# A change to a kernel

A Trainium2 kernel in raw Bass. Each change is traced through the code before it is run; then its result is given, and at the end why.

## The reference

~~~python
import numpy as np
import jax
import jax.numpy as jnp
def _softmax(x, axis=-1):
    return jax.nn.softmax(x, axis=axis)
def _gelu(x):
    return jax.nn.gelu(x, approximate=True)
def _silu(x):
    return jax.nn.silu(x)
def _sigmoid(x):
    return jax.nn.sigmoid(x)
def _layernorm(x, axis=-1, eps=1e-05):
    m = jnp.mean(x, axis=axis, keepdims=True)
    v = jnp.var(x, axis=axis, keepdims=True)
    return (x - m) / jnp.sqrt(v + eps)
def _scatter_add(tgt, idx, src, axis=0):
    return tgt.at[idx].add(src)
def _segment_sum(src, seg, n):
    return jax.ops.segment_sum(src, seg, n)
kernel_name = 'mk_adj_preln_d1_adj_r2_30725a'
def setup_inputs(seed: int=0):
    np.random.seed(seed)
    _w = jnp.asarray
    def _rec_inputs():
        import jax
        import jax.numpy as jnp
        _gk = jax.random.key(seed)
        x = -0.0005207 + 1.001 * jax.random.normal(jax.random.fold_in(_gk, 1), (8192, 128), jnp.float32)
        _a = jax.random.bernoulli(jax.random.fold_in(_gk, 2), 0.00195312, (8192, 8192))
        _a = jnp.logical_or(_a, jnp.swapaxes(_a, -1, -2))
        _a = jnp.logical_or(_a, jnp.eye(8192, dtype=bool))
        _af = _a.astype(jnp.float32)
        _af = _af * jax.random.uniform(jax.random.fold_in(_gk, 3), (8192, 8192), jnp.float32, 0.05, 1)
        adj = _af
        return (x, adj)
    x, adj = _rec_inputs()
    def _L0_gnn_setup():
        import jax, jax.numpy as jnp
        import numpy as np
        ALPHA = 0.1
        N, F = (8192, 128)
        key = jax.random.key(seed)
        k1, k2, k3 = jax.random.split(key, 3)
        x = jax.random.normal(k1, (N, F), dtype=jnp.float32)
        adj = jax.random.uniform(k2, (N, N), dtype=jnp.float32)
        h = jax.random.normal(k3, (N, F), dtype=jnp.float32)
        return {'x': x, 'adj': adj, 'h': h}
    _L0_gnn_all = _L0_gnn_setup()
    _L0_gnn_in = {k: v for k, v in _L0_gnn_all.items() if k in ('h',)}
    del _L0_gnn_all
    return {'x': x, 'adj': adj, 'L0_gnn_h': _L0_gnn_in['h']}
def reference(x, adj, L0_gnn_h):
    import jax
    import jax.numpy as jnp
    def _L0_gnn_ref(x, adj, h):
        import jax, jax.numpy as jnp
        import numpy as np
        ALPHA = 0.1
        N, F = (8192, 128)
        return (1.0 - ALPHA) * (adj @ x) + ALPHA * h
    h = jnp.maximum(_layernorm(x, axis=-1), 0.0)
    x = x + _L0_gnn_ref(h, adj, L0_gnn_h)
    return x
_drawn_inputs = setup_inputs
def setup_inputs(seed=0):
    import zlib
    import numpy as np
    out = dict(_drawn_inputs(seed))
    spreads = {}
    factors = {'L0_gnn_h': 3.787}
    for name, (base, spread) in spreads.items():
        noise = np.random.default_rng([zlib.crc32(name.encode()), seed]).standard_normal(out[name].shape)
        drawn = base * np.exp(spread * noise) if base else spread * noise
        out[name] = jnp.asarray(drawn.astype(out[name].dtype))
    for name, factor in factors.items():
        out[name] = (out[name] * factor).astype(out[name].dtype)
    return out
~~~

## The kernel

This version passes the check below.

~~~python
from contextlib import ExitStack
import concourse.bass as bass
from concourse import mybir
N, F = 8192, 128
P = 128
BLOCKS = N // P
SEG = 512
CHUNKS = N // SEG
QUAD = 4
PIECE = QUAD * SEG
ALPHA = 0.1
EPS = 1e-5
WIDE = 8
QUADS = WIDE // QUAD
WIDE_PIECES = BLOCKS * QUADS
TALL_PIECES = BLOCKS // QUAD
PIECES = WIDE_PIECES + (CHUNKS - WIDE) * TALL_PIECES
RAW_SLOTS, SPLIT_SLOTS = 8, 3
RING = 3
PARTS = {0: 4, 1: 4, 2: 2, 3: 2, 4: 2, 5: 2}
PART_SEMS = sum(PARTS.values())
GROUP_SIZES = [1, 1, 2] + [4] * 15
GROUPS = [(sum(GROUP_SIZES[:g]), sum(GROUP_SIZES[:g + 1])) for g in range(len(GROUP_SIZES))]
GROUP_MAX = max(GROUP_SIZES)
FIRST_STEADY = 4
def steady(g):
    return GROUPS[g][0] * QUADS - 12
LOAD_X = {0: [0, 1], 1: [2], 2: [3]}
for _g in range(FIRST_STEADY, len(GROUPS)):
    LOAD_X.setdefault(steady(_g) - 1, []).append(_g)
FINISH = [(0, WIDE_PIECES), (1, WIDE_PIECES + 3)]
for _j in range(1, CHUNKS - WIDE):
    FINISH.append((WIDE + _j - 1, WIDE_PIECES + TALL_PIECES * _j + 1))
    if _j + 1 < WIDE:
        FINISH.append((_j + 1, WIDE_PIECES + TALL_PIECES * _j + 8))
FINISH.append((CHUNKS - 1, PIECES))
FINISH_AT = {at: n for n, (_, at) in enumerate(FINISH)}
TURN_OF = {c: n for n, (c, _) in enumerate(FINISH)}
WARM_UP = 9
def parts(q):
    n = PARTS.get(q, 1)
    width = PIECE // n
    return [(i, slice(i * width, (i + 1) * width)) for i in range(n)]
def parts_through(q, part=None):
    own = PARTS.get(q, 1) if part is None else part + 1
    return sum(PARTS.get(k, 1) for k in range(q)) + own
def part_of(q, seg):
    return seg * PARTS.get(q, 1) // QUAD
def group_of(block):
    return next(g for g, (a, b) in enumerate(GROUPS) if a <= block < b)
def pieces_of_chunk(c):
    if c < WIDE:
        return WIDE_PIECES - QUADS + c // QUAD + 1
    return WIDE_PIECES + (c - WIDE + 1) * TALL_PIECES
def build(nc, x, adj_wide, adj_tall, res, out):
    fp32, fp32r, bf16 = mybir.dt.float32, mybir.dt.float32r, mybir.dt.bfloat16
    ALU = mybir.AluOpType
    ACT = mybir.ActivationFunctionType
    ctx = ExitStack()
    with ctx:
        def sb(name, shape, dt=fp32):
            return ctx.enter_context(nc.sbuf_tensor(name, shape, dt))
        def sem(name):
            return ctx.enter_context(nc.semaphore(name))
        h_hi = sb("h_hi", [P, BLOCKS, F], fp32r)
        h_lo = sb("h_lo", [P, BLOCKS, F], fp32r)
        raw = sb("raw", [P, RAW_SLOTS, PIECE])
        a_hi = sb("a_hi", [P, SPLIT_SLOTS, PIECE], fp32r)
        a_lo = sb("a_lo", [P, SPLIT_SLOTS, PIECE], fp32r)
        x_sb = sb("x_sb", [P, RING, GROUP_MAX, F])
        h_full = sb("h_full", [P, RING, GROUP_MAX, F])
        res_sb = sb("res_sb", [P, 2, 2, SEG])
        residual = sb("residual", [P, SEG])
        finished = sb("finished", [P, 2, SEG])
        stats = sb("stats", [P, BLOCKS, 6])
        mean_var = sb("mean_var", [P, BLOCKS, 2])
        minus_mean = sb("minus_mean", [P, BLOCKS])
        var_eps = sb("var_eps", [P, BLOCKS])
        exponent = sb("exponent", [P, GROUP_MAX])
        rstd = sb("rstd", [P, BLOCKS])
        shift = sb("shift", [P, BLOCKS])
        warm = sb("warm", [P, SEG], bf16)
        acc = ctx.enter_context(nc.psum_tensor("acc", [P, WIDE, SEG], fp32))
        x_landed = [sem(f"x_landed{g}") for g in range(len(GROUPS))]
        part_landed = [sem(f"part_landed{i}") for i in range(PART_SEMS)]
        raw_landed = [sem(f"raw_landed{s}") for s in range(RAW_SLOTS)]
        res_landed = [sem(f"res_landed{s}") for s in range(2)]
        stored = [sem(f"stored{s}") for s in range(2)]
        warm_ready = sem("warm_ready")
        exponent_ready = sem("exponent_ready")
        stats_ready = sem("stats_ready")
        mean_var_ready = sem("mean_var_ready")
        var_eps_ready = sem("var_eps_ready")
        rstd_ready = sem("rstd_ready")
        scale_ready = sem("scale_ready")
        h_full_ready = sem("h_full_ready")
        h_hi_ready = sem("h_hi_ready")
        h_lo_ready = sem("h_lo_ready")
        first_hi_ready = sem("first_hi_ready")
        hi_ready = sem("hi_ready")
        lo_ready = sem("lo_ready")
        piece_used = sem("piece_used")
        residual_ready = sem("residual_ready")
        finished_ready = sem("finished_ready")
        def landed_turn(q):
            return sum(1 for k in range(q % RAW_SLOTS, q + 1, RAW_SLOTS) if k not in PARTS)
        block = ctx.enter_context(nc.Block())
        def wait_landed(engine, q, i):
            if q in PARTS:
                engine.wait_ge(part_landed[parts_through(q, i) - 1], 16)
            else:
                engine.wait_ge(raw_landed[q % RAW_SLOTS], 16 * landed_turn(q))
        def load_piece(sp, q, i, cols):
            source = (adj_wide[q // QUADS, q % QUADS, :, cols] if q < WIDE_PIECES else
                      adj_tall[(q - WIDE_PIECES) // TALL_PIECES, (q - WIDE_PIECES) % TALL_PIECES, :, cols])
            landed = part_landed[parts_through(q, i) - 1] if q in PARTS else raw_landed[q % RAW_SLOTS]
            sp.dma_start(raw[:, q % RAW_SLOTS, cols], source).then_inc(landed, 16)
        @block.sync
        def _(sp):
            def load_x(g):
                a, b = GROUPS[g]
                if g >= RING:
                    sp.wait_ge(h_full_ready, g - RING + 1)
                sp.dma_start(x_sb[:, g % RING, 0:b - a, :], x[:, a:b, :]).then_inc(x_landed[g], 16)
            def load_residual(n):
                if n >= 2:
                    sp.wait_ge(residual_ready, n - 1)
                sp.dma_start(res_sb[:, n % 2, :, :], res[FINISH[n][0], :, :, :]).then_inc(res_landed[n % 2], 16)
            def store(n):
                sp.wait_ge(finished_ready, n + 1)
                sp.dma_start(out[FINISH[n][0], :, :], finished[:, n % 2, :]).then_inc(stored[n % 2], 16)
            for q in range(PIECES):
                for g in LOAD_X.get(q, []):
                    load_x(g)
                if q >= RAW_SLOTS:
                    sp.wait_ge(lo_ready, parts_through(q - RAW_SLOTS))
                if q:
                    for i, cols in parts(q):
                        load_piece(sp, q, i, cols)
                if q in FINISH_AT:
                    load_residual(FINISH_AT[q])
                if q == PIECES - 8:
                    load_residual(len(FINISH) - 1)
                if q - 9 in FINISH_AT:
                    store(FINISH_AT[q - 9])
            last = len(FINISH) - 1
            sp.wait_ge(finished_ready, last + 1)
            sp.dma_start(out[FINISH[last][0], :, 0:SEG // 2],
                         finished[:, last % 2, 0:SEG // 2]).then_inc(stored[last % 2], 16)
            sp.wait_ge(finished_ready, last + 2)
            sp.dma_start(out[FINISH[last][0], :, SEG // 2:SEG],
                         finished[:, last % 2, SEG // 2:SEG]).then_inc(stored[last % 2], 16)
            sp.wait_ge(stored[(last + 1) % 2], 16 * ((last + 1) // 2))
            sp.wait_ge(stored[last % 2], 16 * (last // 2 + 2))
        @block.gpsimd
        def _(pool):
            nc.gpsimd.memset(warm[:, :], 0.0).then_inc(warm_ready, 1)
            nc.gpsimd.memset(exponent[:, :], -0.5).then_inc(exponent_ready, 1)
            pool.wait_ge(exponent_ready, 1)
            for g, (a, b) in enumerate(GROUPS):
                pool.wait_ge(mean_var_ready, g + 1)
                nc.gpsimd.tensor_scalar(var_eps[:, a:b], mean_var[:, a:b, 1], EPS, None,
                                        ALU.add).then_inc(var_eps_ready, 1)
                nc.gpsimd.tensor_scalar(minus_mean[:, a:b], mean_var[:, a:b, 0], -1.0, None, ALU.mult)
                pool.wait_ge(var_eps_ready, g + 1)
                nc.gpsimd.tensor_tensor(rstd[:, a:b], var_eps[:, a:b], exponent[:, 0:b - a],
                                        ALU.pow).then_inc(rstd_ready, 1)
                pool.wait_ge(rstd_ready, g + 1)
                nc.gpsimd.tensor_tensor(shift[:, a:b], minus_mean[:, a:b], rstd[:, a:b],
                                        ALU.mult).then_inc(scale_ready, 1)
        @block.scalar
        def _(act):
            def normalise(g, first, count):
                a, b = GROUPS[g]
                if first == 0:
                    act.wait_ge(scale_ready, g + 1)
                    if g >= RING:
                        act.wait_ge(h_lo_ready, g - RING + 1)
                for k in range(first, first + count):
                    last = nc.scalar.activation(h_full[:, g % RING, k, :], x_sb[:, g % RING, k, :], ACT.Relu,
                                                bias=shift[:, a + k:a + k + 1], scale=rstd[:, a + k:a + k + 1])
                if first + count == b - a:
                    last.then_inc(h_full_ready, 1)
            def high_h(g):
                a, b = GROUPS[g]
                act.wait_ge(h_full_ready, g + 1)
                nc.scalar.activation(h_hi[:, a:b, :], h_full[:, g % RING, 0:b - a, :],
                                     ACT.Copy).then_inc(h_hi_ready, 1)
            for i, cols in parts(0):
                load_piece(act, 0, i, cols)
            normalise(0, 0, 1)
            high_h(0)
            normalise(1, 0, 1)
            high_h(1)
            for q in range(1, PIECES):
                for i, cols in parts(q):
                    wait_landed(act, q, i)
                    if i == 0 and q >= SPLIT_SLOTS:
                        act.wait_ge(piece_used, q - SPLIT_SLOTS + 1)
                    nc.scalar.activation(a_hi[:, q % SPLIT_SLOTS, cols], raw[:, q % RAW_SLOTS, cols],
                                         ACT.Copy).then_inc(hi_ready, 1)
                if q == 1:
                    normalise(2, 0, 2)
                    high_h(2)
                if q == 5:
                    normalise(3, 0, 2)
                if q == 6:
                    normalise(3, 2, 2)
                    high_h(3)
                for g in range(FIRST_STEADY, len(GROUPS)):
                    if q == steady(g) + 8:
                        normalise(g, 0, 2)
                    if q == steady(g) + 9:
                        normalise(g, 2, 2)
                    if q == steady(g) + 10:
                        high_h(g)
        @block.vector
        def _(dve):
            summed = [0]
            def statistics(g, first, count):
                a, b = GROUPS[g]
                if first == 0:
                    dve.wait_ge(x_landed[g], 16)
                for k in range(first, first + count):
                    last = nc.vector.bn_stats(stats[:, a + k, :], x_sb[:, g % RING, k, :])
                if first + count == b - a:
                    last.then_inc(stats_ready, 1)
            def aggregate(g):
                a, b = GROUPS[g]
                dve.wait_ge(stats_ready, g + 1)
                for k in range(a, b):
                    last = nc.vector.bn_aggr(mean_var[:, k, :], stats[:, k, :])
                last.then_inc(mean_var_ready, 1)
            def low_h(g):
                a, b = GROUPS[g]
                dve.wait_ge(h_hi_ready, g + 1)
                nc.vector.tensor_tensor(h_lo[:, a:b, :], h_full[:, g % RING, 0:b - a, :],
                                        h_hi[:, a:b, :].bitcast(fp32), ALU.subtract).then_inc(h_lo_ready, 1)
            def low_a(q):
                for i, cols in parts(q):
                    if q == 0:
                        dve.wait_ge(first_hi_ready, i + 1)
                    else:
                        dve.wait_ge(hi_ready, parts_through(q, i) - PARTS[0])
                    if i == 0 and q >= SPLIT_SLOTS:
                        dve.wait_ge(piece_used, q - SPLIT_SLOTS + 1)
                    nc.vector.tensor_tensor(a_lo[:, q % SPLIT_SLOTS, cols], raw[:, q % RAW_SLOTS, cols],
                                            a_hi[:, q % SPLIT_SLOTS, cols].bitcast(fp32),
                                            ALU.subtract).then_inc(lo_ready, 1)
            def add_residual(n):
                if n:
                    dve.wait_ge(finished_ready, n)
                dve.wait_ge(res_landed[n % 2], 16 * (n // 2 + 1))
                nc.vector.scalar_tensor_tensor(out=residual[:, :], in0=res_sb[:, n % 2, 1, :], scalar=ALPHA,
                                               in1=res_sb[:, n % 2, 0, :], op0=ALU.mult,
                                               op1=ALU.add).then_inc(residual_ready, 1)
            def finish(n, cols):
                c = FINISH[n][0]
                if cols.start == 0:
                    dve.wait_ge(residual_ready, n + 1)
                    dve.wait_ge(piece_used, pieces_of_chunk(c))
                    if n >= 2:
                        dve.wait_ge(stored[n % 2], 16 * (n // 2))
                nc.vector.scalar_tensor_tensor(out=finished[:, n % 2, cols], in0=acc[:, c % WIDE, cols],
                                               scalar=1.0 - ALPHA, in1=residual[:, cols], op0=ALU.mult,
                                               op1=ALU.add).then_inc(finished_ready, 1)
            statistics(0, 0, 1)
            aggregate(0)
            statistics(1, 0, 1)
            aggregate(1)
            for i, cols in parts(0):
                wait_landed(dve, 0, i)
                nc.vector.tensor_copy(a_hi[:, 0, cols], raw[:, 0, cols]).then_inc(first_hi_ready, 1)
            low_h(0)
            for q in range(PIECES):
                low_a(q)
                if q == 0:
                    low_h(1)
                    statistics(2, 0, 2)
                    aggregate(2)
                if q == 2:
                    low_h(2)
                    statistics(3, 0, 2)
                if q == 3:
                    statistics(3, 2, 2)
                    aggregate(3)
                if q == 7:
                    low_h(3)
                for g in range(FIRST_STEADY, len(GROUPS)):
                    at = steady(g)
                    if at <= q < at + 4:
                        statistics(g, q - at, 1)
                    if q == at + 4:
                        aggregate(g)
                    if q == at + 11:
                        low_h(g)
                if q in FINISH_AT:
                    finish(FINISH_AT[q], slice(0, SEG))
                if q + 2 in FINISH_AT:
                    add_residual(FINISH_AT[q + 2])
            last = len(FINISH) - 1
            finish(last, slice(0, SEG // 2))
            finish(last, slice(SEG // 2, SEG))
        @block.tensor
        def _(pe):
            def wait_hi(q, i):
                if q == 0:
                    pe.wait_ge(first_hi_ready, i + 1)
                else:
                    pe.wait_ge(hi_ready, parts_through(q, i) - PARTS[0])
            pe.wait_ge(warm_ready, 1)
            for _ in range(WARM_UP):
                nc.tensor.matmul(acc[:, WIDE - 1, :], warm[:, 0:P], warm[:, :], start=True, stop=True)
            for q in range(WIDE_PIECES):
                k, quad = q // QUADS, q % QUADS
                slot, g = q % SPLIT_SLOTS, group_of(k)
                if k == GROUPS[g][0] and quad == 0:
                    pe.wait_ge(h_hi_ready, g + 1)
                for j in range(QUAD):
                    cols = slice(j * SEG, (j + 1) * SEG)
                    wait_hi(q, part_of(q, j))
                    nc.tensor.matmul(acc[:, quad * QUAD + j, :], h_hi[:, k, :], a_hi[:, slot, cols],
                                     start=(k == 0), stop=False)
                if k == GROUPS[g][0] and quad == 0:
                    pe.wait_ge(h_lo_ready, g + 1)
                for j in range(QUAD):
                    cols = slice(j * SEG, (j + 1) * SEG)
                    nc.tensor.matmul(acc[:, quad * QUAD + j, :], h_lo[:, k, :], a_hi[:, slot, cols],
                                     start=False, stop=False)
                for j in range(QUAD):
                    cols = slice(j * SEG, (j + 1) * SEG)
                    pe.wait_ge(lo_ready, parts_through(q, part_of(q, j)))
                    last = nc.tensor.matmul(acc[:, quad * QUAD + j, :], h_hi[:, k, :], a_lo[:, slot, cols],
                                            start=False, stop=(k == BLOCKS - 1))
                last.then_inc(piece_used, 1)
            for q in range(WIDE_PIECES, PIECES):
                c, p = WIDE + (q - WIDE_PIECES) // TALL_PIECES, (q - WIDE_PIECES) % TALL_PIECES
                slot, bank = q % SPLIT_SLOTS, acc[:, c % WIDE, :]
                if p == 0:
                    pe.wait_ge(finished_ready, TURN_OF[c % WIDE] + 1)
                wait_hi(q, 0)
                for b in range(QUAD):
                    k, cols = p * QUAD + b, slice(b * SEG, (b + 1) * SEG)
                    nc.tensor.matmul(bank, h_hi[:, k, :], a_hi[:, slot, cols], start=(k == 0), stop=False)
                    nc.tensor.matmul(bank, h_lo[:, k, :], a_hi[:, slot, cols], start=False, stop=False)
                pe.wait_ge(lo_ready, parts_through(q))
                for b in range(QUAD):
                    k, cols = p * QUAD + b, slice(b * SEG, (b + 1) * SEG)
                    last = nc.tensor.matmul(bank, h_hi[:, k, :], a_lo[:, slot, cols], start=False,
                                            stop=(k == BLOCKS - 1))
                last.then_inc(piece_used, 1)
def kernel(x, adj, L0_gnn_h):
    import numpy as np
    import concourse.bacc as bacc
    from concourse.bass_utils import run_bass_kernel_spmd
    x, adj, h0 = np.asarray(x), np.asarray(adj), np.asarray(L0_gnn_h)
    wide = WIDE * SEG
    adj_wide = np.ascontiguousarray(
        adj[:wide].reshape(QUADS, QUAD, SEG, BLOCKS, P).transpose(3, 0, 4, 1, 2)
    ).reshape(BLOCKS, QUADS, P, PIECE)
    adj_tall = np.ascontiguousarray(
        adj[wide:].reshape(CHUNKS - WIDE, SEG, TALL_PIECES, QUAD, P).transpose(0, 2, 4, 3, 1)
    ).reshape(CHUNKS - WIDE, TALL_PIECES, P, PIECE)
    x_t = x.reshape(CHUNKS, SEG, F).transpose(0, 2, 1)
    h0_t = h0.reshape(CHUNKS, SEG, F).transpose(0, 2, 1)
    arrays = {
        "x_dram": np.ascontiguousarray(x.reshape(BLOCKS, P, F).transpose(1, 0, 2)),
        "wide_dram": adj_wide,
        "tall_dram": adj_tall,
        "res_dram": np.ascontiguousarray(np.stack([x_t, h0_t], axis=2)),
    }
    nc = bacc.Bacc("TRN2", target_bir_lowering=False, num_devices=1)
    ins = [nc.dram_tensor(name, a.shape, mybir.dt.from_np(a.dtype), kind="ExternalInput").ap()
           for name, a in arrays.items()]
    out = nc.dram_tensor("out_dram", (CHUNKS, F, SEG), mybir.dt.float32, kind="ExternalOutput").ap()
    build(nc, *ins, out)
    result = run_bass_kernel_spmd(nc, [arrays], core_ids=[0]).results[0]["out_dram"]
    return np.ascontiguousarray(result.reshape(CHUNKS, F, SEG).transpose(0, 2, 1)).reshape(N, F)
~~~

## The check

Each version is built for the chip and then run in the instruction-level simulator with its race detector on. The run must end, and the outputs must be finite and agree with the reference within bounds. A version can fail by a data race, a semaphore race, a deadlock, NaN or inf, wrong values, a read of memory that it has not written, or a refusal by the build. The simulator fills memory that was never written with NaN and refuses most reads of bytes that still belong to an earlier tile.

## Change 1, to the kernel above

~~~diff
--- before.py
+++ after.py
@@ -15,19 +15,31 @@
 WIDE_PIECES = BLOCKS * QUADS
 TALL_PIECES = BLOCKS // QUAD
 PIECES = WIDE_PIECES + (CHUNKS - WIDE) * TALL_PIECES
-RAW_SLOTS, SPLIT_SLOTS = 8, 3
-RING = 3
-PARTS = {0: 4, 1: 4, 2: 2, 3: 2, 4: 2, 5: 2}
+NATIVE = QUADS
+RAW_SLOTS, SPLIT_SLOTS = 6, 3
+PARTS = {0: 4, 1: 4}
+PARTS.update({_q: 2 for _q in range(2, 10)})
 PART_SEMS = sum(PARTS.values())
-GROUP_SIZES = [1, 1, 2] + [4] * 15
-GROUPS = [(sum(GROUP_SIZES[:g]), sum(GROUP_SIZES[:g + 1])) for g in range(len(GROUP_SIZES))]
-GROUP_MAX = max(GROUP_SIZES)
-FIRST_STEADY = 4
-def steady(g):
-    return GROUPS[g][0] * QUADS - 12
-LOAD_X = {0: [0, 1], 1: [2], 2: [3]}
-for _g in range(FIRST_STEADY, len(GROUPS)):
-    LOAD_X.setdefault(steady(_g) - 1, []).append(_g)
+UNIT = 4
+UNITS = BLOCKS // UNIT
+X_RING, H_RING = 6, 4
+GROUPS = [(0, 1), (1, 4), (4, 8), (8, 12), (12, 16)] + [(_b, _b + 8) for _b in range(16, BLOCKS, 8)]
+STATS_AT, AGGREGATE_AT, SHIFT_AT, SCALE_AT, LOW_H_AT, LOAD_X_AT = {}, {}, {}, {}, {}, {}
+for _g, (_a, _b) in enumerate(GROUPS):
+    if _g < 3:
+        continue
+    _single = _b - _a == UNIT
+    _d = 5 if _g == 3 else 2 * _a - 12 if _single else 2 * _a - 19
+    for _k in range(_a, _b):
+        STATS_AT.setdefault(_d + _k - _a, []).append(_k)
+    _end = _d + _b - _a
+    AGGREGATE_AT[_end] = _g
+    SHIFT_AT[_end + 1] = _g
+    for _u in range(_a // UNIT, _b // UNIT):
+        _s = _end + 3 + 2 * (_u - _a // UNIT)
+        SCALE_AT[_s], SCALE_AT[_s + 1] = (_u, 0), (_u, 1)
+        LOW_H_AT[_s + 2] = _u
+        LOAD_X_AT[_d - 1 + 4 * (_u - _a // UNIT)] = _u
 FINISH = [(0, WIDE_PIECES), (1, WIDE_PIECES + 3)]
 for _j in range(1, CHUNKS - WIDE):
     FINISH.append((WIDE + _j - 1, WIDE_PIECES + TALL_PIECES * _j + 1))
@@ -36,18 +48,23 @@
 FINISH.append((CHUNKS - 1, PIECES))
 FINISH_AT = {at: n for n, (_, at) in enumerate(FINISH)}
 TURN_OF = {c: n for n, (c, _) in enumerate(FINISH)}
-WARM_UP = 9
+RES_RING = 8
+RES_LOAD_AT, RES_SUM_AT = {}, {}
+for _n, (_, _at) in enumerate(FINISH):
+    RES_LOAD_AT[12 + 12 * _n if _n < RES_RING else _at - 5] = _n
+    RES_SUM_AT[20 + 12 * _n if _n < RES_RING else _at - 2] = _n
+WARM_UP = 12
 def parts(q):
     n = PARTS.get(q, 1)
     width = PIECE // n
     return [(i, slice(i * width, (i + 1) * width)) for i in range(n)]
-def parts_through(q, part=None):
-    own = PARTS.get(q, 1) if part is None else part + 1
-    return sum(PARTS.get(k, 1) for k in range(q)) + own
+def part_number(q, i):
+    return sum(PARTS.get(k, 1) for k in range(q)) + i
+def split_through(q, i=None):
+    own = PARTS.get(q, 1) if i is None else i + 1
+    return sum(PARTS.get(k, 1) for k in range(NATIVE, q)) + own
 def part_of(q, seg):
     return seg * PARTS.get(q, 1) // QUAD
-def group_of(block):
-    return next(g for g, (a, b) in enumerate(GROUPS) if a <= block < b)
 def pieces_of_chunk(c):
     if c < WIDE:
         return WIDE_PIECES - QUADS + c // QUAD + 1
@@ -67,24 +84,23 @@
         raw = sb("raw", [P, RAW_SLOTS, PIECE])
         a_hi = sb("a_hi", [P, SPLIT_SLOTS, PIECE], fp32r)
         a_lo = sb("a_lo", [P, SPLIT_SLOTS, PIECE], fp32r)
-        x_sb = sb("x_sb", [P, RING, GROUP_MAX, F])
-        h_full = sb("h_full", [P, RING, GROUP_MAX, F])
-        res_sb = sb("res_sb", [P, 2, 2, SEG])
-        residual = sb("residual", [P, SEG])
+        x_sb = sb("x_sb", [P, X_RING * UNIT, F])
+        h_full = sb("h_full", [P, H_RING * UNIT, F])
+        res_sb = sb("res_sb", [P, 2, SEG])
+        residual = sb("residual", [P, RES_RING, SEG])
         finished = sb("finished", [P, 2, SEG])
         stats = sb("stats", [P, BLOCKS, 6])
         mean_var = sb("mean_var", [P, BLOCKS, 2])
-        minus_mean = sb("minus_mean", [P, BLOCKS])
         var_eps = sb("var_eps", [P, BLOCKS])
-        exponent = sb("exponent", [P, GROUP_MAX])
+        exponent = sb("exponent", [P, 2 * UNIT])
         rstd = sb("rstd", [P, BLOCKS])
         shift = sb("shift", [P, BLOCKS])
         warm = sb("warm", [P, SEG], bf16)
         acc = ctx.enter_context(nc.psum_tensor("acc", [P, WIDE, SEG], fp32))
-        x_landed = [sem(f"x_landed{g}") for g in range(len(GROUPS))]
+        x_landed = [sem(f"x_landed{n}") for n in range(UNITS + 1)]
         part_landed = [sem(f"part_landed{i}") for i in range(PART_SEMS)]
         raw_landed = [sem(f"raw_landed{s}") for s in range(RAW_SLOTS)]
-        res_landed = [sem(f"res_landed{s}") for s in range(2)]
+        res_landed = sem("res_landed")
         stored = [sem(f"stored{s}") for s in range(2)]
         warm_ready = sem("warm_ready")
         exponent_ready = sem("exponent_ready")
@@ -92,11 +108,12 @@
         mean_var_ready = sem("mean_var_ready")
         var_eps_ready = sem("var_eps_ready")
         rstd_ready = sem("rstd_ready")
+        positive_ready = sem("positive_ready")
         scale_ready = sem("scale_ready")
+        first_h_ready = sem("first_h_ready")
         h_full_ready = sem("h_full_ready")
         h_hi_ready = sem("h_hi_ready")
         h_lo_ready = sem("h_lo_ready")
-        first_hi_ready = sem("first_hi_ready")
         hi_ready = sem("hi_ready")
         lo_ready = sem("lo_ready")
         piece_used = sem("piece_used")
@@ -104,45 +121,53 @@
         finished_ready = sem("finished_ready")
         def landed_turn(q):
             return sum(1 for k in range(q % RAW_SLOTS, q + 1, RAW_SLOTS) if k not in PARTS)
-        block = ctx.enter_context(nc.Block())
         def wait_landed(engine, q, i):
             if q in PARTS:
-                engine.wait_ge(part_landed[parts_through(q, i) - 1], 16)
+                engine.wait_ge(part_landed[part_number(q, i)], 16)
             else:
                 engine.wait_ge(raw_landed[q % RAW_SLOTS], 16 * landed_turn(q))
-        def load_piece(sp, q, i, cols):
-            source = (adj_wide[q // QUADS, q % QUADS, :, cols] if q < WIDE_PIECES else
-                      adj_tall[(q - WIDE_PIECES) // TALL_PIECES, (q - WIDE_PIECES) % TALL_PIECES, :, cols])
-            landed = part_landed[parts_through(q, i) - 1] if q in PARTS else raw_landed[q % RAW_SLOTS]
-            sp.dma_start(raw[:, q % RAW_SLOTS, cols], source).then_inc(landed, 16)
+        def in_x(k):
+            return k % (X_RING * UNIT)
+        def in_h(k):
+            return k % (H_RING * UNIT)
+        block = ctx.enter_context(nc.Block())
         @block.sync
         def _(sp):
-            def load_x(g):
-                a, b = GROUPS[g]
-                if g >= RING:
-                    sp.wait_ge(h_full_ready, g - RING + 1)
-                sp.dma_start(x_sb[:, g % RING, 0:b - a, :], x[:, a:b, :]).then_inc(x_landed[g], 16)
+            def load_x(n, a, b):
+                if a >= X_RING * UNIT:
+                    sp.wait_ge(h_full_ready, a // UNIT - X_RING + 1)
+                sp.dma_start(x_sb[:, in_x(a):in_x(a) + b - a, :], x[:, a:b, :]).then_inc(x_landed[n], 16)
+            def load_piece(q):
+                if q >= RAW_SLOTS + NATIVE:
+                    sp.wait_ge(lo_ready, split_through(q - RAW_SLOTS))
+                elif q >= RAW_SLOTS:
+                    sp.wait_ge(piece_used, q - RAW_SLOTS + 1)
+                for i, cols in parts(q):
+                    source = (adj_wide[q // QUADS, q % QUADS, :, cols] if q < WIDE_PIECES else
+                              adj_tall[(q - WIDE_PIECES) // TALL_PIECES, (q - WIDE_PIECES) % TALL_PIECES, :, cols])
+                    landed = part_landed[part_number(q, i)] if q in PARTS else raw_landed[q % RAW_SLOTS]
+                    sp.dma_start(raw[:, q % RAW_SLOTS, cols], source).then_inc(landed, 16)
             def load_residual(n):
-                if n >= 2:
-                    sp.wait_ge(residual_ready, n - 1)
-                sp.dma_start(res_sb[:, n % 2, :, :], res[FINISH[n][0], :, :, :]).then_inc(res_landed[n % 2], 16)
+                if n:
+                    sp.wait_ge(residual_ready, n)
+                sp.dma_start(res_sb[:, :, :], res[FINISH[n][0], :, :, :]).then_inc(res_landed, 16)
             def store(n):
                 sp.wait_ge(finished_ready, n + 1)
                 sp.dma_start(out[FINISH[n][0], :, :], finished[:, n % 2, :]).then_inc(stored[n % 2], 16)
-            for q in range(PIECES):
-                for g in LOAD_X.get(q, []):
-                    load_x(g)
-                if q >= RAW_SLOTS:
-                    sp.wait_ge(lo_ready, parts_through(q - RAW_SLOTS))
-                if q:
-                    for i, cols in parts(q):
-                        load_piece(sp, q, i, cols)
-                if q in FINISH_AT:
-                    load_residual(FINISH_AT[q])
-                if q == PIECES - 8:
-                    load_residual(len(FINISH) - 1)
-                if q - 9 in FINISH_AT:
-                    store(FINISH_AT[q - 9])
+            load_x(0, 0, 1)
+            load_piece(0)
+            load_x(1, 1, UNIT)
+            load_piece(1)
+            load_x(2, UNIT, 2 * UNIT)
+            for q in range(NATIVE, PIECES):
+                if q in LOAD_X_AT:
+                    u = LOAD_X_AT[q]
+                    load_x(u + 1, u * UNIT, (u + 1) * UNIT)
+                load_piece(q)
+                if q in RES_LOAD_AT:
+                    load_residual(RES_LOAD_AT[q])
+                if q - RAW_SLOTS - 1 in FINISH_AT:
+                    store(FINISH_AT[q - RAW_SLOTS - 1])
             last = len(FINISH) - 1
             sp.wait_ge(finished_ready, last + 1)
             sp.dma_start(out[FINISH[last][0], :, 0:SEG // 2],
@@ -158,101 +183,90 @@
             nc.gpsimd.memset(exponent[:, :], -0.5).then_inc(exponent_ready, 1)
             pool.wait_ge(exponent_ready, 1)
             for g, (a, b) in enumerate(GROUPS):
-                pool.wait_ge(mean_var_ready, g + 1)
-                nc.gpsimd.tensor_scalar(var_eps[:, a:b], mean_var[:, a:b, 1], EPS, None,
-                                        ALU.add).then_inc(var_eps_ready, 1)
-                nc.gpsimd.tensor_scalar(minus_mean[:, a:b], mean_var[:, a:b, 0], -1.0, None, ALU.mult)
                 pool.wait_ge(var_eps_ready, g + 1)
                 nc.gpsimd.tensor_tensor(rstd[:, a:b], var_eps[:, a:b], exponent[:, 0:b - a],
                                         ALU.pow).then_inc(rstd_ready, 1)
-                pool.wait_ge(rstd_ready, g + 1)
-                nc.gpsimd.tensor_tensor(shift[:, a:b], minus_mean[:, a:b], rstd[:, a:b],
-                                        ALU.mult).then_inc(scale_ready, 1)
         @block.scalar
         def _(act):
-            def normalise(g, first, count):
-                a, b = GROUPS[g]
-                if first == 0:
-                    act.wait_ge(scale_ready, g + 1)
-                    if g >= RING:
-                        act.wait_ge(h_lo_ready, g - RING + 1)
-                for k in range(first, first + count):
-                    last = nc.scalar.activation(h_full[:, g % RING, k, :], x_sb[:, g % RING, k, :], ACT.Relu,
-                                                bias=shift[:, a + k:a + k + 1], scale=rstd[:, a + k:a + k + 1])
-                if first + count == b - a:
+            def scale_h(blocks):
+                for k in blocks:
+                    last = nc.scalar.activation(h_full[:, in_h(k), :], x_sb[:, in_x(k), :], ACT.Relu,
+                                                bias=shift[:, k:k + 1], scale=rstd[:, k:k + 1])
+                return last
+            def high_h(u):
+                act.wait_ge(h_full_ready, u + 1)
+                a, at = u * UNIT, in_h(u * UNIT)
+                nc.scalar.activation(h_hi[:, a:a + UNIT, :], h_full[:, at:at + UNIT, :],
+                                     ACT.Copy).then_inc(h_hi_ready, 1)
+            def scale_unit(u, half):
+                a = u * UNIT + 2 * half
+                if half == 0:
+                    g = next(g for g, (first, end) in enumerate(GROUPS) if first <= a < end)
+                    act.wait_ge(scale_ready, g)
+                    if u >= H_RING:
+                        act.wait_ge(h_lo_ready, u - H_RING + 1)
+                last = scale_h(range(a, a + 2))
+                if half == 1:
                     last.then_inc(h_full_ready, 1)
-            def high_h(g):
-                a, b = GROUPS[g]
-                act.wait_ge(h_full_ready, g + 1)
-                nc.scalar.activation(h_hi[:, a:b, :], h_full[:, g % RING, 0:b - a, :],
-                                     ACT.Copy).then_inc(h_hi_ready, 1)
-            for i, cols in parts(0):
-                load_piece(act, 0, i, cols)
-            normalise(0, 0, 1)
+                    high_h(u)
+            act.wait_ge(scale_ready, 1)
+            scale_h(range(1, UNIT)).then_inc(h_full_ready, 1)
+            act.wait_ge(first_h_ready, 1)
             high_h(0)
-            normalise(1, 0, 1)
-            high_h(1)
-            for q in range(1, PIECES):
+            for q in range(NATIVE, PIECES):
                 for i, cols in parts(q):
                     wait_landed(act, q, i)
-                    if i == 0 and q >= SPLIT_SLOTS:
+                    if i == 0 and q >= NATIVE + SPLIT_SLOTS:
                         act.wait_ge(piece_used, q - SPLIT_SLOTS + 1)
                     nc.scalar.activation(a_hi[:, q % SPLIT_SLOTS, cols], raw[:, q % RAW_SLOTS, cols],
                                          ACT.Copy).then_inc(hi_ready, 1)
-                if q == 1:
-                    normalise(2, 0, 2)
-                    high_h(2)
+                if q == 4:
+                    scale_unit(1, 0)
                 if q == 5:
-                    normalise(3, 0, 2)
-                if q == 6:
-                    normalise(3, 2, 2)
-                    high_h(3)
-                for g in range(FIRST_STEADY, len(GROUPS)):
-                    if q == steady(g) + 8:
-                        normalise(g, 0, 2)
-                    if q == steady(g) + 9:
-                        normalise(g, 2, 2)
-                    if q == steady(g) + 10:
-                        high_h(g)
+                    scale_unit(1, 1)
+                if q in SCALE_AT:
+                    scale_unit(*SCALE_AT[q])
         @block.vector
         def _(dve):
-            summed = [0]
-            def statistics(g, first, count):
-                a, b = GROUPS[g]
-                if first == 0:
-                    dve.wait_ge(x_landed[g], 16)
-                for k in range(first, first + count):
-                    last = nc.vector.bn_stats(stats[:, a + k, :], x_sb[:, g % RING, k, :])
-                if first + count == b - a:
-                    last.then_inc(stats_ready, 1)
+            def statistics(k):
+                return nc.vector.bn_stats(stats[:, k, :], x_sb[:, in_x(k), :])
+            def wait_x(k):
+                if k % UNIT == 0 and k:
+                    dve.wait_ge(x_landed[k // UNIT + 1], 16)
             def aggregate(g):
                 a, b = GROUPS[g]
                 dve.wait_ge(stats_ready, g + 1)
                 for k in range(a, b):
                     last = nc.vector.bn_aggr(mean_var[:, k, :], stats[:, k, :])
                 last.then_inc(mean_var_ready, 1)
-            def low_h(g):
+                dve.wait_ge(mean_var_ready, g + 1)
+                nc.vector.tensor_scalar(var_eps[:, a:b], mean_var[:, a:b, 1], EPS, None,
+                                        ALU.add).then_inc(var_eps_ready, 1)
+            def make_shift(g):
                 a, b = GROUPS[g]
-                dve.wait_ge(h_hi_ready, g + 1)
-                nc.vector.tensor_tensor(h_lo[:, a:b, :], h_full[:, g % RING, 0:b - a, :],
-                                        h_hi[:, a:b, :].bitcast(fp32), ALU.subtract).then_inc(h_lo_ready, 1)
+                dve.wait_ge(rstd_ready, g + 1)
+                nc.vector.scalar_tensor_tensor(out=shift[:, a:b], in0=mean_var[:, a:b, 0], scalar=-1.0,
+                                               in1=rstd[:, a:b], op0=ALU.mult,
+                                               op1=ALU.mult).then_inc(scale_ready, 1)
+            def low_h(u):
+                a, at = u * UNIT, in_h(u * UNIT)
+                dve.wait_ge(h_hi_ready, u + 1)
+                nc.vector.tensor_tensor(h_lo[:, a:a + UNIT, :], h_full[:, at:at + UNIT, :],
+                                        h_hi[:, a:a + UNIT, :].bitcast(fp32), ALU.subtract).then_inc(h_lo_ready, 1)
             def low_a(q):
                 for i, cols in parts(q):
-                    if q == 0:
-                        dve.wait_ge(first_hi_ready, i + 1)
-                    else:
-                        dve.wait_ge(hi_ready, parts_through(q, i) - PARTS[0])
-                    if i == 0 and q >= SPLIT_SLOTS:
+                    dve.wait_ge(hi_ready, split_through(q, i))
+                    if i == 0 and q >= NATIVE + SPLIT_SLOTS:
                         dve.wait_ge(piece_used, q - SPLIT_SLOTS + 1)
                     nc.vector.tensor_tensor(a_lo[:, q % SPLIT_SLOTS, cols], raw[:, q % RAW_SLOTS, cols],
                                             a_hi[:, q % SPLIT_SLOTS, cols].bitcast(fp32),
                                             ALU.subtract).then_inc(lo_ready, 1)
             def add_residual(n):
-                if n:
-                    dve.wait_ge(finished_ready, n)
-                dve.wait_ge(res_landed[n % 2], 16 * (n // 2 + 1))
-                nc.vector.scalar_tensor_tensor(out=residual[:, :], in0=res_sb[:, n % 2, 1, :], scalar=ALPHA,
-                                               in1=res_sb[:, n % 2, 0, :], op0=ALU.mult,
+                dve.wait_ge(res_landed, 16 * (n + 1))
+                if n >= RES_RING:
+                    dve.wait_ge(finished_ready, n - RES_RING + 1)
+                nc.vector.scalar_tensor_tensor(out=residual[:, n % RES_RING, :], in0=res_sb[:, 1, :], scalar=ALPHA,
+                                               in1=res_sb[:, 0, :], op0=ALU.mult,
                                                op1=ALU.add).then_inc(residual_ready, 1)
             def finish(n, cols):
                 c = FINISH[n][0]
@@ -262,74 +276,84 @@
                     if n >= 2:
                         dve.wait_ge(stored[n % 2], 16 * (n // 2))
                 nc.vector.scalar_tensor_tensor(out=finished[:, n % 2, cols], in0=acc[:, c % WIDE, cols],
-                                               scalar=1.0 - ALPHA, in1=residual[:, cols], op0=ALU.mult,
-                                               op1=ALU.add).then_inc(finished_ready, 1)
-            statistics(0, 0, 1)
+                                               scalar=1.0 - ALPHA, in1=residual[:, n % RES_RING, cols],
+                                               op0=ALU.mult, op1=ALU.add).then_inc(finished_ready, 1)
+            dve.wait_ge(x_landed[0], 16)
+            statistics(0).then_inc(stats_ready, 1)
             aggregate(0)
-            statistics(1, 0, 1)
+            nc.vector.tensor_scalar(x_sb[:, 0, :], x_sb[:, 0, :], mean_var[:, 0, 0:1], 0.0, ALU.subtract,
+                                    ALU.max).then_inc(positive_ready, 1)
+            dve.wait_ge(positive_ready, 1)
+            dve.wait_ge(rstd_ready, 1)
+            nc.vector.tensor_scalar(h_full[:, 0, :], x_sb[:, 0, :], rstd[:, 0:1], None,
+                                    ALU.mult).then_inc(first_h_ready, 1)
+            dve.wait_ge(x_landed[1], 16)
+            for k in range(1, UNIT):
+                last = statistics(k)
+            last.then_inc(stats_ready, 1)
             aggregate(1)
-            for i, cols in parts(0):
-                wait_landed(dve, 0, i)
-                nc.vector.tensor_copy(a_hi[:, 0, cols], raw[:, 0, cols]).then_inc(first_hi_ready, 1)
+            make_shift(1)
+            dve.wait_ge(x_landed[2], 16)
+            for k in range(UNIT, 2 * UNIT):
+                last = statistics(k)
+            last.then_inc(stats_ready, 1)
+            aggregate(2)
             low_h(0)
-            for q in range(PIECES):
+            for q in range(NATIVE, PIECES):
                 low_a(q)
-                if q == 0:
+                if q == NATIVE:
+                    make_shift(2)
+                if q == 6:
                     low_h(1)
-                    statistics(2, 0, 2)
-                    aggregate(2)
-                if q == 2:
-                    low_h(2)
-                    statistics(3, 0, 2)
-                if q == 3:
-                    statistics(3, 2, 2)
-                    aggregate(3)
-                if q == 7:
-                    low_h(3)
-                for g in range(FIRST_STEADY, len(GROUPS)):
-                    at = steady(g)
-                    if at <= q < at + 4:
-                        statistics(g, q - at, 1)
-                    if q == at + 4:
-                        aggregate(g)
-                    if q == at + 11:
-                        low_h(g)
+                for k in STATS_AT.get(q, []):
+                    wait_x(k)
+                    last = statistics(k)
+                    if any(k == end - 1 for _, end in GROUPS):
+                        last.then_inc(stats_ready, 1)
+                if q in AGGREGATE_AT:
+                    aggregate(AGGREGATE_AT[q])
+                if q in SHIFT_AT:
+                    make_shift(SHIFT_AT[q])
+                if q in LOW_H_AT:
+                    low_h(LOW_H_AT[q])
                 if q in FINISH_AT:
                     finish(FINISH_AT[q], slice(0, SEG))
-                if q + 2 in FINISH_AT:
-                    add_residual(FINISH_AT[q + 2])
+                if q in RES_SUM_AT:
+                    add_residual(RES_SUM_AT[q])
             last = len(FINISH) - 1
             finish(last, slice(0, SEG // 2))
             finish(last, slice(SEG // 2, SEG))
         @block.tensor
         def _(pe):
-            def wait_hi(q, i):
-                if q == 0:
-                    pe.wait_ge(first_hi_ready, i + 1)
-                else:
-                    pe.wait_ge(hi_ready, parts_through(q, i) - PARTS[0])
             pe.wait_ge(warm_ready, 1)
             for _ in range(WARM_UP):
                 nc.tensor.matmul(acc[:, WIDE - 1, :], warm[:, 0:P], warm[:, :], start=True, stop=True)
-            for q in range(WIDE_PIECES):
-                k, quad = q // QUADS, q % QUADS
-                slot, g = q % SPLIT_SLOTS, group_of(k)
-                if k == GROUPS[g][0] and quad == 0:
-                    pe.wait_ge(h_hi_ready, g + 1)
+            pe.wait_ge(first_h_ready, 1)
+            for q in range(NATIVE):
+                for j in range(QUAD):
+                    wait_landed(pe, q, part_of(q, j))
+                    last = nc.tensor.matmul(acc[:, q * QUAD + j, :], h_full[:, 0, :],
+                                            raw[:, q, j * SEG:(j + 1) * SEG], start=True, stop=False)
+                last.then_inc(piece_used, 1)
+            for q in range(NATIVE, WIDE_PIECES):
+                k, quad, slot = q // QUADS, q % QUADS, q % SPLIT_SLOTS
+                fresh = quad == 0 and (k == 1 or k % UNIT == 0)
+                if fresh:
+                    pe.wait_ge(h_hi_ready, k // UNIT + 1)
                 for j in range(QUAD):
                     cols = slice(j * SEG, (j + 1) * SEG)
-                    wait_hi(q, part_of(q, j))
+                    pe.wait_ge(hi_ready, split_through(q, part_of(q, j)))
                     nc.tensor.matmul(acc[:, quad * QUAD + j, :], h_hi[:, k, :], a_hi[:, slot, cols],
-                                     start=(k == 0), stop=False)
-                if k == GROUPS[g][0] and quad == 0:
-                    pe.wait_ge(h_lo_ready, g + 1)
+                                     start=False, stop=False)
+                if fresh:
+                    pe.wait_ge(h_lo_ready, k // UNIT + 1)
                 for j in range(QUAD):
                     cols = slice(j * SEG, (j + 1) * SEG)
                     nc.tensor.matmul(acc[:, quad * QUAD + j, :], h_lo[:, k, :], a_hi[:, slot, cols],
                                      start=False, stop=False)
                 for j in range(QUAD):
                     cols = slice(j * SEG, (j + 1) * SEG)
-                    pe.wait_ge(lo_ready, parts_through(q, part_of(q, j)))
+                    pe.wait_ge(lo_ready, split_through(q, part_of(q, j)))
                     last = nc.tensor.matmul(acc[:, quad * QUAD + j, :], h_hi[:, k, :], a_lo[:, slot, cols],
                                             start=False, stop=(k == BLOCKS - 1))
                 last.then_inc(piece_used, 1)
@@ -338,12 +362,12 @@
                 slot, bank = q % SPLIT_SLOTS, acc[:, c % WIDE, :]
                 if p == 0:
                     pe.wait_ge(finished_ready, TURN_OF[c % WIDE] + 1)
-                wait_hi(q, 0)
+                pe.wait_ge(hi_ready, split_through(q))
                 for b in range(QUAD):
                     k, cols = p * QUAD + b, slice(b * SEG, (b + 1) * SEG)
                     nc.tensor.matmul(bank, h_hi[:, k, :], a_hi[:, slot, cols], start=(k == 0), stop=False)
                     nc.tensor.matmul(bank, h_lo[:, k, :], a_hi[:, slot, cols], start=False, stop=False)
-                pe.wait_ge(lo_ready, parts_through(q))
+                pe.wait_ge(lo_ready, split_through(q))
                 for b in range(QUAD):
                     k, cols = p * QUAD + b, slice(b * SEG, (b + 1) * SEG)
                     last = nc.tensor.matmul(bank, h_hi[:, k, :], a_lo[:, slot, cols], start=False,
~~~

### Trace

1. Hunks in order.
   - Constants: `NATIVE = 2`, `RAW_SLOTS` 8→6, `PARTS` for pieces 0 to 9, units of 4 blocks, groups up to 8 blocks, and schedule tables for stats, shift, scale, low_h, x loads and residuals.
   - Buffers: `x_sb` has 24 blocks, `h_full` 16, `res_sb` one slot, `residual` 8 slots; `minus_mean` is gone.
   - Semaphores: `positive_ready` and `first_h_ready` are new, `first_hi_ready` is gone, `res_landed` is single.
   - SP: all loads, with new waits.
   - Pool: only the pow.
   - ACT: unit-wise scaling, splits from piece 2.
   - DVE: block 0 built here, plus `make_shift` and the residual ring.
   - PE: pieces 0 and 1 run `h_full[:, 0, :]` against `raw`.

2. Space, in bytes per partition. `h_hi`+`h_lo` 65536, `raw` 49152, `a_hi`+`a_lo` 49152, `x_sb` 12288, `h_full` 8192, `res_sb` 4096, `residual` 16384, `finished` 4096. That is 208896. The small ones are 1536+512+256+32+256+256+1024 = 3872, total 212768. The Trainium skill's SBUF page gives about 208 KiB usable, 212992. It fits by 224 bytes; a small builder reserve is not printed and stays a risk. PSUM is unchanged at 8 banks. Semaphores: 17+24+6+1+2+17 = 67, below the 256 on the core, of which some are reserved.

3. Block 0 on DVE. `aggregate(0)` waits `stats_ready` 1, then `mean_var_ready` 1, then makes `var_eps`. The in-place `tensor_scalar` on `x_sb[:, 0, :]` follows both waits, so bn_stats has finished reading. `positive_ready` and `rstd_ready` 1 stand before the multiply. max(x-mean, 0)*rstd equals relu of the normalised value because rstd is positive. `shift[:, 0]` is never written; is it read? `scale_h(range(1, UNIT))` starts at 1, so it is not.

4. Group counts. Only `make_shift` increments `scale_ready`, and it starts with g=1, so group g is count g. ACT waits 1 for blocks 1 to 3 and `g` in `scale_unit`. `high_h(0)` needs blocks 0 to 3: it waits `h_full_ready` 1 and `first_h_ready` 1. ACT also reads `rstd` from Pool; DVE's `rstd_ready` wait precedes the `scale_ready` increment, which orders it. Pool's dropped `mean_var_ready` wait goes with the dropped reads. `exponent` holds 8 columns, matching 8-block groups.

5. Native matmuls. PE waits `first_h_ready` and `part_landed[part_number(q, part_of(q, j))]`, four parts per piece. Both operands are fp32 and the output is one bank of 512 columns. Banks 0 to 3 and 4 to 7 open with `start=True`; warm-up in bank 7 is earlier on the same queue. Later wide matmuls use `start=False`, including k=1, so the k=0 product is retained. The set bits are exactly those columns.

6. Is `raw` reused too soon? Piece 6 takes slot 0 after `piece_used` 1, piece 7 slot 1 after 2. Piece 8 waits `lo_ready` `split_through(2)` = 2, meaning both halves of piece 2, and low_a itself follows hi. Piece 10 is the first on `raw_landed[4]`: `landed_turn(10)` = 1 since piece 4 is in `PARTS`. Piece 255 waits for the split of 249. Each `raw_landed` increment is consumed before the next load of that slot is issued.

7. Split slots. Pieces 2, 3, 4 take slots 2, 0, 1 unguarded and fresh. Piece 5 waits `piece_used` 3, pieces 0 to 2. `hi_ready` now comes from ACT alone and all users count with `split_through`.

8. `h_full[:, 0, :]` is read by PE, while unit 4 overwrites it after only `h_lo_ready` 1. Is PE ordered? Group 5 has d=13, end=21, so unit 4 scales at q=24, after ACT's `piece_used` 22. That covers pieces 0 and 1.

9. `x_sb` slot 0: unit 6 loads at q=28 with `h_full_ready` ≥ 1. DVE's access to block 0 precedes `first_h_ready`, then `h_hi_ready` 1, which `low_h(0)` waits for before any `lo_ready` increment. SP has already waited `lo_ready` for piece 21, so it is ordered.

10. Tables. Group 3: stats 5 to 8, aggregate 9, shift 10, scale 12 and 13, low_h 14, needed by PE at 16. Group 4: stats 12 to 15, aggregate 16, scale 19 and 20, low_h 21, needed at 24. Group 5: stats 13 to 20, aggregate 21, units at 24 and 26, low_h 26 and 28, needed at 32 and 40. Group 4 and 5 stats interleave, but increments come only at blocks 15 then 23, so counts 5 and 6 stay in order. Last group: d=93, unit 15 scaled 106 and 107, low_h 108, needed at 120. No keys collide. x loads at 4, 11, 12, 16, 28, 32 precede their stats.

11. Startup cycle? PE piece 2 needs `h_hi_ready` 1 and `h_lo_ready` 1; `low_h(0)` precedes DVE's loop. Unit 1: shift after low_a(2), ACT at 4 and 5, `low_h(1)` after low_a(6), PE needs it at piece 8. DVE at piece 6 needs only `piece_used` 4, so the chain advances.

12. Residuals. FINISH positions: 128, 131, 145, 152, 161, 168, 177, 184, 193, 200, ..., 241, 256. Loads for n=0 to 7 are at 12+12n, sums at 20+12n. Load 1 at SP 24 waits `residual_ready` 1, made at DVE 20, whose pieces are issued. Load 9 at 195 needs sum 8 at 191; load 15 at 251, sum at 254, inside the loop. One load is in flight, so `res_landed` 16(n+1) is exact. Sum 8 waits `finished_ready` 1 before reusing slot 0, and finishes 0 to 7 are done by 191.

13. Stores now come at finish+7: store 0 at 135, before finish 2 at 145; store 13 at 239, store 14 at 248. The tail expects 8 stores on `stored[0]` and 7+2 on `stored[1]`, which match. PE's bank reuse keeps `finished_ready`, e.g. piece 128 waits 1, supplied after low_a(128), which needs only `piece_used` 126.

14. Operands: `mean_var[:, a:b, 0]` and `rstd[:, a:b]` have equal shapes; all new DVE operands lie in SBUF. No removed name is still used.

15. Weighing: no fault was found. The riskiest new access is the overwrite of `h_full` slot 0 after PE's native read, closed by ACT's `piece_used` wait at q=24. The residual doubt is the 224-byte margin. The forecast is a pass.

Verdict before the run: it passes the check (chance of passing: 85 in 100).

### Result

The version passed the check. It also gave the right result on a Trainium2 chip.

## Why change 1 passed

A near version deadlocked:

~~~text
DeadlockException: Deadlock detected!
simulate(): machine quiescent with 54 timeline(s) still parked — deadlock:
  core 0 I-115: parked on SemWait { wait: SyncWait { sync_type: semaphore, id: 163, ant_name: Some("lo_ready"), wait_mode: sem_ge_imm, wait_value: Some(24), wait_reg: None }, receive_overhead_ns: 0 }
  core 0 I-1718: parked on SemWait { wait: SyncWait { sync_type: semaphore, id: 152, ant_name: Some("stats_ready"), wait_mode: sem_ge_imm, wait_value: Some(5), wait_reg: None }, receive_overhead_ns: 7 }
[cut]
~~~

From that version to this one:

~~~diff
--- before.py
+++ after.py
@@ -32,5 +32,5 @@
     _d = 5 if _g == 3 else 2 * _a - 12 if _single else 2 * _a - 19
     for _k in range(_a, _b):
-        STATS_AT[_d + _k - _a] = _k
+        STATS_AT.setdefault(_d + _k - _a, []).append(_k)
     _end = _d + _b - _a
     AGGREGATE_AT[_end] = _g
@@ -306,6 +306,5 @@
                 if q == 6:
                     low_h(1)
-                if q in STATS_AT:
-                    k = STATS_AT[q]
+                for k in STATS_AT.get(q, []):
                     wait_x(k)
                     last = statistics(k)
~~~

The change could most easily have broken where two groups share trips of `STATS_AT`. Group 4 (blocks 12 to 15) has `_d` = 12 and keys 12 to 15. Group 5 (blocks 16 to 23) has `_d` = 13 and keys 13 to 20. Keys 13, 14 and 15 therefore hold two blocks each.

`STATS_AT.setdefault(_d + _k - _a, []).append(_k)` keeps both, and `for k in STATS_AT.get(q, []):` runs both. At q=15 blocks 15 and 18 are done, and block 15 raises `stats_ready` to 5. At q=16 `aggregate(4)` waits for 5 and passes.

The near version wrote `STATS_AT[_d + _k - _a] = _k`, so blocks 16, 17 and 18 replaced 13, 14 and 15. The increment of block 15 vanished. `stats_ready` stayed at 4, and the next increment, at block 23, lay at q=20, behind the wait on the same engine. That is the parked `stats_ready` 5.

With DVE stopped after `low_a(16)`, `lo_ready` is 16+7 = 23. The parked wait for 24 asks for piece 17; it is likely SP's load of piece 23 or PE at piece 17. The deciding rule comes from the code: each counted wait needs its increment, and a dict assignment drops the earlier value. The message confirms it.

The trace in hindsight. The forecast was right. Step 10 decided it: it placed the stats of groups 4 and 5 and found increments at block 15, then block 23. Its words "No keys collide" are false: by its own spans, 12 to 15 and 13 to 20, `STATS_AT` keys 13, 14 and 15 are each used twice. The list made by `setdefault` keeps both blocks, a line the trace never cites. Step 15 called the `h_full` overwrite the riskiest access, but the near version failed on the shared keys. The pass settles step 2's doubt: 212768 bytes were accepted by the build.

To carry over. When a change schedules work through a dict keyed by loop trip, compute the keys of neighbouring groups, above all where the group size changes, and check that a shared key keeps every entry that carries a semaphore increment.
